# A change to a kernel

A Trainium2 kernel in raw Bass. Each change is traced through the code before it is run; then its result is given, and at the end why.

## The inputs

From the reference program:

~~~python
kernel_name = 'mk_adaln_ffn_d2_seqx_r8_19e266'
~~~

The reference program's inputs, by name, type and shape:

~~~text
x: float32 [16, 128, 128]
fside_BxSxS_0: float32 [16, 128, 128]
itok_B_18_1004: int32 [16]
itok_B_0_2: int32 [16]
L0_cond_Wq: float32 [128, 128]
L0_cond_bq: float32 [128]
L0_cond_Wk: float32 [128, 128]
L0_cond_bk: float32 [128]
L0_cond_Wv: float32 [128, 128]
L0_cond_bv: float32 [128]
L0_cond_Wo: float32 [128, 128]
L0_cond_bo: float32 [128]
L0_cond_b_prev: float32 [1, 1, 128]
L0_cond_b_self: float32 [1, 1, 128]
L0_ffn_gate_w: float32 [128, 24]
L0_ffn_gate_b: float32 [24]
L0_ffn_w1: float32 [24, 128, 512]
L0_ffn_b1: float32 [24, 512]
L0_ffn_w2: float32 [24, 512, 128]
L0_ffn_b2: float32 [24, 128]
L1_cond_W1: float32 [128, 32]
L1_cond_b1: float32 [32]
L1_cond_v: float32 [32]
L1_ffn_gate_w: float32 [8, 128]
L1_ffn_w_gate: float32 [8, 128, 176]
L1_ffn_w_up: float32 [8, 128, 176]
L1_ffn_w_down: float32 [8, 176, 128]
L1_ffn_sw_gate: float32 [128, 352]
L1_ffn_sw_up: float32 [128, 352]
L1_ffn_sw_down: float32 [352, 128]
~~~

## The kernel

This version passes the check below. Parts that the changes do not touch are left out, as marked.

~~~python
from contextlib import ExitStack
import concourse.bass as bass
from concourse import mybir
ALU = mybir.AluOpType
ACT = mybir.ActivationFunctionType
AX_X = mybir.AxisListType.X
F32 = mybir.dt.float32
BF16 = mybir.dt.bfloat16
I32 = mybir.dt.int32
U32 = mybir.dt.uint32
P = 128
B = 16
# ... lines 13 to 17 left out
E0, F0 = 24, 512
# ... lines 19 to 21 left out
RING = 4
# ... lines 23 to 28 left out
EXTRA_MAX = B * 2
EXTRA = EXTRA_MAX + 1
YROWS = B * P * 2 + 1
# ... lines 32 to 50 left out
def attention_moe_kernel(nc, a, out, xs0_dram, ys_dram, xs1_dram, ys1_dram):
    ctx = ExitStack()
    with ctx:
        def sb(name, shape, dt=F32):
            return ctx.enter_context(nc.sbuf_tensor(name, shape, dt))
        def bank(name):
            return ctx.enter_context(nc.psum_tensor(name, [P, 512], F32))
        def sem(name):
            return ctx.enter_context(nc.semaphore(name))
# ... lines 60 to 62 left out
        before = sb("before", [P, P], BF16)
# ... lines 64 to 111 left out
        kA = sb("kA", [P, P])
        qb, prod = (sb(n, [P, P]) for n in ("qb", "prod"))
        valid = poolbias
        cself, cdiff = sb("cself", [P, 1]), sb("cdiff", [P, 1])
        qexp = [sb(f"qexp{i}", [P, H, P]) for i in range(2)]
        v_third = sb("v_third", [P, NJ, P])
        v_room = [qexp[0][:, NJ:2 * NJ, :], qexp[1][:, NJ:2 * NJ, :], v_third[:, :, :]]
        v32 = [t.rearrange("p j (a c) -> p (j a) c", c=32) for t in v_room]
        v_flat = [t.rearrange("p j c -> p (j c)") for t in v_room]
        oT = qexp[0][:, 2 * NJ:2 * NJ + 2, :].rearrange("p g q -> p (g q)")
        kexp = [t[:, 3 * NJ:4 * NJ, :] for t in qexp]
        rowmask = sb("rowmask", [P, NG])
        mx = sb("mx", [P, H])
        ntop = sb("ntop", [P, H])
        sm = sb("sm", [P, H])
        nself = [sb(f"nself{i}", [P, H]) for i in range(2)]
        y_token = sb("y_token", [P, 1])
        ws = [sb(f"ws{i}", [P, H]) for i in range(2)]
        ps = [sb(f"ps{i}", [P, NJ, P]) for i in range(2)]
        pT = [sb(f"pT{i}", [P, NJ * P]) for i in range(2)]
        den, rec = sb("den", [P, H]), sb("rec", [P, H])
        t1, t2 = sb("t1", [P, P]), sb("t2", [P, P])
        att = [sb(f"att{i}", [P, P]) for i in range(2)]
        attT = [sb(f"attT{i}", [P, P]) for i in range(2)]
        rows_all = sb("rows_all", [P, 2, B, RW])
        rows = [rows_all[:, k, :, :] for k in range(2)]
        lg = sb("lg", [P, E0])
        top8 = sb("top8", [P, 8])
        topi = sb("topi", [P, 8], U32)
        topf = sb("topf", [P, 2])
        picked = [sb(f"picked{i}", [P, E0], BF16) for i in range(2)]
        onehot = sb("onehot", [P, B, 2, E0])
        gap = sb("gap", [P, B])
        held = sb("held", [P, E0])
        rank = sb("rank", [P, E0])
        rsel = sb("rsel", [P, 2, E0])
        slotf = sb("slotf", [P, B, 2])
        slots = sb("slots", [P, B, 2], U32)
        gelu_warm = sb("gelu_warm", [P, 1])
        g1, g2, eg = sb("g1", [P, B]), sb("g2", [P, B]), sb("eg", [P, B])
        cnt, cnt4 = sb("cnt", [P, E0]), sb("cnt4", [P, E0])
        most4 = sb("most4", [P, 1])
        ntf = sb("ntf", [P, E0])
        nti = sb("nti", [P, E0], I32)
        incl = sb("incl", [P, E0])
        below, under = sb("below", [P, E0]), sb("under", [P, E0])
        ej, tj = sb("ej", [P, 1]), sb("tj", [P, 1])
        table = sb("table", [P, 2])
        pad_level = sb("pad_level", [P, 1])
        pow32 = sb("pow32", [1, RING])
        pow64 = sb("pow64", [1, RING])
        pow2048 = sb("pow2048", [1, 2])
        packed = sb("packed", [1, 2 * EXTRA_MAX])
        wordf = sb("wordf", [1, EXTRA_MAX // RING + EXTRA_MAX // 2])
        round_words = sb("round_words", [1, EXTRA_MAX // RING], I32)
        offset_words = sb("offset_words", [1, EXTRA_MAX // 2], I32)
        cnt_early, full, upto = (sb(n, [P, E0]) for n in ("cnt_early", "full", "upto"))
        turn_e, at_e, sel_e = (sb(n, [P, E0]) for n in ("turn_e", "at_e", "sel_e"))
        first_e, late_e = sb("first_e", [P, 1]), sb("late_e", [P, 1])
        packed_e = sb("packed_e", [1, E0])
        wordf_e = sb("wordf_e", [1, E0 // RING])
        order_words = sb("order_words", [1, E0 // RING], I32)
        of_ej, cj, over = sb("of_ej", [P, E0]), sb("cj", [P, 1]), sb("over", [P, 1])
        spread = sb("spread", [P, P], BF16)
# ... lines 176 to 182 stand in the diff
        w1 = [sb(f"w1_{r}", [P, F0 + C0]) for r in ring]
        w2_all = sb("w2_all", [P, E0, C0 * P])
        xT = [sb(f"xT{i}", [P, P]) for i in range(2)]
        hT = [sb(f"hT{i}", [P, C0, P]) for i in range(2)]
        yb = [sb(f"yb{r}", [P, P]) for r in ring]
        w2_r = [t[:, :, :].rearrange("p j k -> p (j k)") for t in ps] + [t[:, :] for t in pT]
        b2_r = [t[:, :] for t in att + attT]
        y12 = [qexp[0][:, 2 * BLK * i:2 * BLK * (i + 1), :].rearrange("p (b k) d -> p b k d", k=2) for i in range(2)]
        mix1, mix2, ms, pe_ = (qexp[1][:, BLK * i:BLK * (i + 1), :] for i in range(4))
        xr = [sb(f"xr{i}", [P, BLK, P]) for i in range(2)]
        yy = [qexp[i // 2][:, 2 * BLK * (i % 2):2 * BLK * (i % 2 + 1), :].rearrange("p (b k) d -> p b k d", k=2) for i in range(NB)]
        late = w2_all[:, :, :].rearrange("p e f -> p (e f)")
        part = lambda n, m=1: late[:, W * n:W * (n + m)]
        x2 = part(0, 4).rearrange("p (b d) -> p b d", b=B)
        x2T = [part(4), part(23)]
        th = sb("th", [A1, W])
        nm = sb("nm", [P, BLK])
        psum_ = sb("psum_", [P, BLK])
        sc_, rs_ = sb("sc_", [P, BLK]), sb("rs_", [P, BLK])
        pn = part(5).rearrange("p (b d) -> p b d", b=BLK)
        pnT = part(6)
        plT = [part(n) for n in (7, 8, 14, 15)]
        fill = sb("fill", [P, RW])
        l8 = sb("l8", [P, BLK, E1])
        ls10, e10 = (sb(n, [P, BLK, E1 + 2]) for n in ("ls10", "e10"))
        z8 = sb("z8", [P, BLK])
        top1 = sb("top1", [P, BLK, 8])
        topi1 = sb("topi1", [P, BLK, 8], U32)
        topf1 = sb("topf1", [P, BLK, 2])
        oh1 = sb("oh1", [P, BLK, 2, E1])
        pickb = sb("pickb", [P, BLK, E1], BF16)
        held1 = sb("held1", [P, NB + 1, E1])
        region1 = sb("region1", [P, E1])
        rank1 = sb("rank1", [P, BLK, E1])
        rsel1 = sb("rsel1", [P, BLK, 2, E1])
        placef1 = sb("placef1", [P, 2 * BLK])
        places1 = sb("places1", [P, B, 2], U32)
        s8, r8 = sb("s8", [P, BLK]), sb("r8", [P, BLK])
        gs1 = sb("gs1", [P, BLK, 2])
        nti1 = sb("nti1", [P, NB, E1], I32)
        ntf1 = sb("ntf1", [P, NB, E1])
        under_level = sb("under_level", [P, LEVELS1, E1])
        at_level, past1, under1 = (sb(n, [P, LEVELS1]) for n in ("at_level", "past1", "under1"))
        lev1, base1, turn1 = (sb(n, [P, 1]) for n in ("lev1", "base1", "turn1"))
        alive1, prefix1, sel1 = (sb(n, [P, E1]) for n in ("alive1", "prefix1", "sel1"))
        table1 = sb("table1", [P, 2])
        most1 = sb("most1", [P, NB - 1])
        upto1 = sb("upto1", [P, NB - 1, E1])
        bound1 = sb("bound1", [P, NB - 1])
        bounds1 = sb("bounds1", [P, NB - 1], I32)
        spare = aux[:, B * P:(B + E0) * P]
        words1 = sb("words1", [1, TILES1 // 8], I32)
        place1 = sb("place1", [1, WORDS1], I32)
        pow8 = sb("pow8", [1, 8])
        pow256 = sb("pow256", [1, 3])
        scaled1 = sb("scaled1", [1, 3 * WORDS1])
        wordp1 = sb("wordp1", [1, WORDS1])
        wordf1 = sb("wordf1", [1, TILES1 // 8])
        sg = [part(9 + i) for i in range(2)]
        hsh = [part(11 + c) for c in range(NS1)]
        xt1 = [late[:, 16 * W + RW * r:16 * W + RW * (r + 1)] for r in range(RING1)]
        yb1 = [late[:, 16 * W + RW * RING1 + P * r:16 * W + RW * RING1 + P * (r + 1)] for r in range(RING1)]
        xT1 = [part(22)[:, P * i:P * (i + 1)] for i in range(2)]
        ht1 = [spare[:, 1024 + 256 * i:1280 + 256 * i] for i in range(2)]
        hT1 = [spare[:, 1536 + 256 * i:1792 + 256 * i] for i in range(2)]
        sg1 = [spare[:, 2048 + 256 * i:2048 + 256 * i + F1] for i in range(2)]
        w_att = sem("w_att")
        w_rest = sem("w_rest")
        w_l1 = sem("w_l1")
        pool_const = sem("pool_const")
        dve_const = sem("dve_const")
        cb_in_ps = sem("cb_in_ps")
        cb_ready = sem("cb_ready")
        wog_ready = sem("wog_ready")
        s_in = [sem(f"s_in{i}") for i in range(2)]
        t_in_ps = sem("t_in_ps")
        a_in_ps = sem("a_in_ps")
        qb_ready = sem("qb_ready")
        t1_ready = sem("t1_ready")
        mid_in_ps = sem("mid_in_ps")
        mid_read = sem("mid_read")
        z_in_ps = sem("z_in_ps")
        kqv_in_ps = sem("kqv_in_ps")
        kT_ready = sem("kT_ready")
        kA_ready = sem("kA_ready")
        rows_masked = sem("rows_masked")
        prod_ready = sem("prod_ready")
        qexp_pool = sem("qexp_pool")
        v_ready = sem("v_ready")
        shift_ready = sem("shift_ready")
        ws_ready = sem("ws_ready")
        top_ready = sem("top_ready")
        oT_ready = sem("oT_ready")
        v_zeroed = sem("v_zeroed")
        kexp_ready = sem("kexp_ready")
        exp_done = sem("exp_done")
        pT_in_ps = sem("pT_in_ps")
        pT_ready = sem("pT_ready")
        pv_done = sem("pv_done")
        att_ready = sem("att_ready")
        att_in_ps = sem("att_in_ps")
        attT_ready = sem("attT_ready")
        q_in_ps = sem("q_in_ps")
        a_ready = sem("a_ready")
        picks_ready = sem("picks_ready")
        slots_ready = sem("slots_ready")
        slots_cast = sem("slots_cast")
# ... lines 290 to 296 stand in the diff
        chain_o = sem("chain_o")
        firsts_filled = sem("firsts_filled")
        lg_ready = sem("lg_ready")
        xa_ready = sem("xa_ready")
        chain_q = sem("chain_q")
        chain_n = sem("chain_n")
        chain_m = sem("chain_m")
        chain_l = sem("chain_l")
        chain_r = sem("chain_r")
        chain_t = sem("chain_t")
        chain_c = sem("chain_c")
        carried = sem("carried")
        chain_x = sem("chain_x")
        chain_b = sem("chain_b")
        table_ready = sem("table_ready")
        table_in_ps = sem("table_in_ps")
        plan_ready = sem("plan_ready")
        gap_exp = sem("gap_exp")
        biases_in = sem("biases_in")
        w2_in = sem("w2_in")
        tile_in = [sem(f"tile_in{r}") for r in ring]
        xT_in_ps = sem("xT_in_ps")
        xT_ready = sem("xT_ready")
        hid_in_ps = sem("hid_in_ps")
        gelu_done = sem("gelu_done")
        y_ready = sem("y_ready")
        weights_kept = sem("weights_kept")
        y_out = [sem(f"y_out{r}") for r in ring]
        y12_in = [sem(f"y12_in{i}") for i in range(2)]
        xr_in = [sem(f"xr_in{i}") for i in range(2)]
        x2_ready = sem("x2_ready")
        x2T_in_ps = sem("x2T_in_ps")
        x2T_ready = sem("x2T_ready")
        th_in_ps = sem("th_in_ps")
        th_done = sem("th_done")
        bend_in_ps = sem("bend_in_ps")
        bend_ready = sem("bend_ready")
        pool_exp = sem("pool_exp")
        pn_ready = sem("pn_ready")
        pn_in_ps = sem("pn_in_ps")
        pnT_ready = sem("pnT_ready")
        pl_in_ps = sem("pl_in_ps")
        plT_ready = sem("plT_ready")
        ro_in_ps = sem("ro_in_ps")
        ro_ready = sem("ro_ready")
        lg1_in_ps = sem("lg1_in_ps")
        ls_ready = sem("ls_ready")
        e_done = sem("e_done")
        picks1_ready = sem("picks1_ready")
        rank1_in_ps = sem("rank1_in_ps")
        places_ready = sem("places_ready")
        gates1_ready = sem("gates1_ready")
        gu_in_ps = sem("gu_in_ps")
        silu_done = sem("silu_done")
        hsh_ready = sem("hsh_ready")
        out_acc = sem("out_acc")
        shared_in = sem("shared_in")
        filled = sem("filled")
        ht1_zero = sem("ht1_zero")
        rows_sent = sem("rows_sent")
        plan1_ready = sem("plan1_ready")
        xt1_in = [sem(f"xt1_in{r}") for r in range(RING1)]
        xT1_in_ps = sem("xT1_in_ps")
        xT1_ready = sem("xT1_ready")
# ... lines 361 to 391 left out
        def place(g, t):
# ... lines 393 to 404 left out
        def carry(eng):
            eng.sem_inc(carried, 1)
        def clamped(value, most):
            return nc.s_assert_within(value, 0, most, skip_runtime_bounds_check_because="the table's entries are clamped to this on the chip")
        def round_word(eng, n):
            return eng.value_load(round_words[0:1, bass.ds(n, 1)], min_val=0, max_val=32 ** RING - 1)
# ... lines 411 to 418 left out
        def _(sp):
# ... lines 420 to 453 left out
            def load_y12(k):
                sp.dma_start(y12[k % 2], ys_dram[1:YROWS, :].rearrange("(b t k) d -> t b k d", t=P, k=2)[:, BLK * k:BLK * (k + 1), :, :]).then_inc(y12_in[k % 2], 16)
            def load_w1(r, e):
                sp.dma_start(w1[r][:, :], w1_d[bass.ds(e, 1)].rearrange("o d f -> (o d) f")).then_inc(tile_in[r], 16)
# ... lines 458 to 464 left out
            for n in range(E0 // RING):
                if n > 0:
                    word = order_word(sp, n)
                for r in ring:
                    j, e = RING * n + r, of_order(word, r)
                    late = (word // (64 ** r * 32)) % 2
                    if n > 0:
                        sp.wait_ge(xT_ready, j - RING + 1)
                    sp.wait_ge(lists_full, late + 1)
                    sp.dma_start(xt[r][:, :], xs0_m[bass.ds(e * RUNS0, 1)].rearrange("o p d -> (o p) d")).then_inc(xt_in[r], 16)
# ... lines 475 to 481 left out
            with sp.Fori(0, nr) as n:
                experts = round_word(sp, n)
                offsets = [sp.value_load(offset_words[0:1, bass.ds(2 * n + h, 1)], min_val=0, max_val=2048 ** 2 - 1) for h in range(2)]
                for r in ring:
# ... lines 486 to 488 left out
                    sp.wait_ge(xT_ready, E0 - RING + 1 + j)
                    sp.dma_start(xt[r][:, :], xs0_dram[bass.ds(e * REGION0 + row, P), :]).then_inc(xt_in[r], 16)
                    sp.wait_ge(gelu_done, C0 * (E0 - RING + 1 + j))
                    load_w1(r, e)
            sp.wait_ge(xT_ready, E0 - RING + 1 + RING * nr)
            sp.dma_start(xt[0][:, :], xs0_m[0]).then_inc(xt_in[0], 16)
            for r in ring:
                sp.wait_ge(y_out[r], whole)
            load_y12(0)
            for r in ring:
                sp.wait_ge(y_out[r], 16 * (E0 // RING) + 16 * nr)
# ... lines 500 to 508 left out
            for j in range(TILES1):
# ... lines 510 to 515 left out
                sp.dma_start(xt1[r][:, :], xs1_j[bass.ds(m, 1)].rearrange("o p d -> (o p) d")).then_inc(xt1_in[r], 16)
# ... lines 517 to 533 left out
        def _(pool):
# ... lines 535 to 553 left out
            done(g.memset(before[:, :], 1.0))
            done(select(before[:, :], ALU.is_gt, [[1, P]], 0, -1, 0.0))
            done(g.iota(iota_e[:, :], pattern=[[1, E0]], base=0, channel_multiplier=0, allow_small_or_imprecise_dtypes=True))
            done(g.iota(region_of[:, :], pattern=[[REGION0, E0]], base=0, channel_multiplier=0, allow_small_or_imprecise_dtypes=True))
            done(g.iota(held[:, :], pattern=[[REGION0, E0]], base=0, channel_multiplier=0, allow_small_or_imprecise_dtypes=True))
            done(g.memset(ones_e[:, :], 1.0))
            done(g.memset(fill[:, :], 0.0))
            done(g.iota(fill[:, P:P + 1].bitcast(U32), pattern=[[0, 1]], base=YS1 + 1, channel_multiplier=1))
            assert steps[0] == CONSTS
            def second_layer_constants(i):
                if i == 0:
                    done(g.memset(prebias[:, :], 0.0))
                    done(select(prebias[:, :], ALU.is_ge, [[-1, P]], 0, 1, -BIG))
                    done(g.memset(postbias[:, :], 0.0))
                    done(select(postbias[:, :], ALU.is_ge, [[1, P]], 0, -1, -BIG))
                    done(g.memset(clozebias[:, :], 0.0))
                    done(select(clozebias[:, :], ALU.not_equal, [[-1, P]], 0, 1, -BIG))
                if i == 1:
                    for k in range(2):
                        done(g.iota(rows[k][:, :, P:P + 1].bitcast(U32), pattern=[[2 * P, B], [0, 1]], base=k + 1, channel_multiplier=2))
                    done(g.memset(rows_all[:, :, :, P + 1:P + 2], 0.0))
                    for t in range(RING):
                        done(g.memset(pow32[0:1, t:t + 1], float(32 ** t)))
                        done(g.memset(pow64[0:1, t:t + 1], float(64 ** t)))
                    done(g.memset(pow2048[0:1, 0:1], 1.0))
                    done(g.memset(pow2048[0:1, 1:2], 2048.0))
                    for t in range(8):
                        done(g.memset(pow8[0:1, t:t + 1], float(8 ** t)))
                    for t in range(3):
                        done(g.memset(pow256[0:1, t:t + 1], float(256 ** t)))
                    done(g.iota(region1[:, :], pattern=[[REGION, E1]], base=0, channel_multiplier=0, allow_small_or_imprecise_dtypes=True))
                    done(g.iota(held1[:, 0, :], pattern=[[REGION, E1]], base=0, channel_multiplier=0, allow_small_or_imprecise_dtypes=True))
                    assert steps[0] == ALL_CONSTS
            def expand(b):
                if b == 0:
                    pool.wait_ge(rows_masked, 1)
                    pool.wait_ge(chain_c, HEADS_MASKED)
                atleast(pool, a_in_ps, 4 * (b - 1))
                if b > 0:
                    pool.wait_ge(kA_ready, b + 1)
                    g.tensor_tensor(kexp[b % 2], kA[:, :].unsqueeze(1).broadcast_to([P, NG, P]),
                                    rowmask[:, :].unsqueeze(2).broadcast_to([P, NG, P]), ALU.mult).then_inc(kexp_ready, 1)
                pool.wait_ge(qb_ready, b + 1)
                g.tensor_tensor(qexp[b % 2][:, 0:NJ, :], qb[:, :].unsqueeze(1).broadcast_to([P, NJ, P]),
                                headmask[:, :].unsqueeze(2).broadcast_to([P, NJ, P]), ALU.mult).then_inc(qexp_pool, 1)
            def send_tokens(b):
                pool.wait_ge(slots_ready, b + 1)
                g.tensor_copy(slots[:, b, :], slotf[:, b, :]).then_inc(slots_cast, 1)
                pool.wait_ge(slots_cast, b + 1)
                pool.wait_ge(a_ready, b + 1)
                if b == 0:
                    pool.wait_ge(firsts_filled, 16)
                for k in range(2):
                    g.indirect_dma_start(xs0_dram, bass.IndirectOffsetOnAxis(ap=slots[:, b, k:k + 1], axis=0),
                                         rows[k][:, b, :], None).then_inc(scattered_early if b < EARLY else scattered_late, 16)
            pool.sem_inc(lists_full, 1)
            for i in range(1, STEPS + 1):
                if active(i, 7):
                    send_tokens(i - 7)
                if active(i, 1):
                    expand(i - 1)
                second_layer_constants(i - 1)
            pool.wait_ge(scattered_late, 32 * (B - EARLY))
            pool.sem_inc(lists_full, 1)
# ... lines 618 to 626 stand in the diff
                pool.wait_ge(y_ready, e + 1)
# ... lines 628 to 644 stand in the diff
                pool.wait_ge(gates1_ready, k + 1)
                for t in range(BLK):
                    b = BLK * k + t
                    for s in range(2):
                        g.indirect_dma_start(xs1_dram, bass.IndirectOffsetOnAxis(ap=places1[:, b, s:s + 1], axis=0),
                                             rows[s][:, b, :], None).then_inc(rows_sent, 16)
            add_residual(2)
            add_residual(3)
            for k in range(NB):
                send_rows(k)
            for j in range(TILES1):
                r = j % RING1
                pool.wait_ge(yb1_ready, j + 1)
                pool.wait_ge(xt1_in[r], 16 * (j // RING1 + 1))
                g.indirect_dma_start(ys1_dram, bass.IndirectOffsetOnAxis(ap=xt1[r][:, P:P + 1].bitcast(U32), axis=0),
                                     yb1[r][:, :], None, bounds_check=YS1, oob_is_err=False).then_inc(y1_sent[r], 16)
        @block.tensor
        def _(pe):
            pe.wait_ge(w_att, 16 * 2)
            pe.wait_ge(pool_const, FIRST_CONSTS)
            for n, (w, c) in enumerate(((wk, 0), (wk, 1), (wq, 1))):
                mm_ = pe.matmul(psY[:, n:n + 1], w, cols[:, c:c + 1], start=True, stop=True)
            mm_.then_inc(cb_in_ps, 1)
            def scores(b, g):
                if not 0 <= b < B:
                    return
                if g == 0:
                    pe.wait_ge(qexp_pool, b + 1)
                    pe.wait_ge(kexp_ready, b + 1)
                atleast(pe, exp_done, 4 * b + (g - 1))
                pe.matmul(psA[g % 2][:, :], qexp[b % 2][:, g, :], kexp[b % 2].rearrange("p g k -> p (g k)"), start=True, stop=True).then_inc(a_in_ps, 1)
            def turned_weights(b, g):
                if not 0 <= b < B:
                    return
                pe.wait_ge(exp_done, 4 * b + (g + 1))
                atleast(pe, pT_ready, 4 * b + (g - 1))
                for j in range(NJ):
                    m = pe.transpose(psT[g % 2][:, j * P:(j + 1) * P], ps[g % 2][:, j, :], ident[:, :])
                m.then_inc(pT_in_ps, 1)
            def weighted_values(b, g):
                if not 0 <= b < B:
                    return
                pe.wait_ge(pT_ready, 4 * b + (g + 1))
                if g == 0:
                    pe.wait_ge(v_ready, b + 1)
                    atleast(pe, oT_ready, b)
                a, o = g // 2, g % 2
                for t in range(NG):
                    at = 32 * place(g, t) - 16 * o
                    m = pe.matmul(psO[32 * t:32 * (t + 1), a * P:(a + 1) * P], v_flat[b % 3][:, at:at + 32],
                                  pT[g % 2][:, t * P:(t + 1) * P], start=(o == 0), stop=(o == 1))
                m.then_inc(pv_done, 1)
            words0 = []
            for i in range(1, STEPS):
                new = xfT[(i - 1) % 2]
                scores(i - 2, 0)
                turned_weights(i - 3, 2)
                weighted_values(i - 3, 1)
                if active(i, 1):
                    if i == 1:
                        pe.wait_ge(dve_const, 2)
                    pe.wait_ge(s_in[(i - 1) % 2], 16 * ((i - 1) // 2 + 1))
                    atleast(pe, v_ready, i - 1)
                    atleast(pe, attT_ready, i - 4)
# ... lines 709 to 765 left out
                elif active(i, 3):
# ... lines 767 to 784 left out
            def up(j, r, n, first):
                pe.wait_ge(tile_in[r], 16 * (n + 1))
                pe.wait_ge(xT_ready, j + 1)
# ... lines 788 to 796 left out
            def w2_ordered(j):
                e = of_order(words0[j // RING], j % RING)
                return lambda c: w2_all[:, bass.ds(e, 1), c * P:(c + 1) * P].rearrange("p o d -> p (o d)")
            def down_extra(j, r):
                pe.wait_ge(weights_kept, 2 * j + 3)
# ... lines 802 to 804 left out
            for j in range(E0):
# ... lines 806 to 811 left out
                if j == TABLE_TILE:
                    pe.wait_ge(table_ready, 1)
                    pe.wait_ge(y_ready, TABLE_TILE - 1)
# ... lines 815 to 819 left out
                if j > 0:
                    if j >= 3:
                        pe.wait_ge(y_ready, j - 2)
                    down(j - 1, (j - 1) % RING, w2_ordered(j - 1))
            nr = pe.value_load(rounds[0:1, 0:1], min_val=EXTRA_MIN // RING, max_val=EXTRA_MAX // RING)
            first_extra = E0 // RING
            def extra(j, r, n):
                up(E0 + j, r, n + first_extra, False)
                transpose_tile(E0 + 1 + j, (r + 1) % RING, n + first_extra + (r + 1) // RING)
                pe.wait_ge(y_ready, E0 - 2 + j)
# ... lines 830 to 839 left out
            pe.wait_ge(y_ready, E0 - 2 + nr * RING)
# ... lines 841 to 908 left out
            pe.wait_ge(y_ready, E0 + nr * RING)
# ... lines 910 to 970 left out
            def up1(j):
# ... lines 972 to 975 left out
                pe.matmul(banks[2 + j % 2][:, 0:2 * F1], xT1[j % 2][:, :], wgu1[:, bass.ds(e, 1), :].rearrange("p o f -> p (o f)"),
# ... lines 977 to 984 left out
            def down1(j):
# ... lines 986 to 990 left out
                pe.matmul(y, hT1[j % 2][:, 0:P], wda1[:, bass.ds(e, 1), :].rearrange("p o d -> p (o d)"), start=True, stop=False)
                pe.matmul(y, hT1[j % 2][:, P:2 * P], wdb1[:, bass.ds(e, 1), :].rearrange("p o d -> p (o d)"), start=False, stop=True).then_inc(y1_in_ps, 1)
# ... lines 993 to 1005 left out
        def _(act):
# ... lines 1007 to 1009 left out
            def weights(b, g):
# ... lines 1011 to 1014 left out
                for t in range(NG):
                    h = place(g, t)
# ... lines 1017 to 1173 left out
        def _(dve):
# ... lines 1175 to 1334 left out
                    dve.wait_ge(kA_ready, 1)
                    v.tensor_tensor(kexp[0], kA[:, :].unsqueeze(1).broadcast_to([P, NG, P]),
                                    rowmask[:, :].unsqueeze(2).broadcast_to([P, NG, P]), ALU.mult).then_inc(kexp_ready, 1)
                below_maximum(i - 2, 2)
                if active(i, 6):
                    cr.join()
                    cr.link(v.tensor_tensor(rsel[:, :, :], onehot[:, i - 6, :, :], rank[:, :].unsqueeze(1).broadcast_to([P, 2, E0]), ALU.mult))
                    v.tensor_reduce(slotf[:, i - 6, :], rsel[:, :, :], AX_X, ALU.add).then_inc(slots_ready, 1)
                    if i - 6 == BLK - 1:
                        cc.add(v.tensor_tensor(cnt4[:, :], held[:, :], region_of[:, :], ALU.subtract))
                below_maximum(i - 2, 3)
                if active(i, 2):
                    atleast(dve, ws_ready, i - 2)
                    dve.wait_ge(top_ready, 4 * (i - 1))
                    v.tensor_tensor(sm[:, :], ntop[:, :], nself[i % 2][:, :], ALU.subtract).then_inc(shift_ready, 1)
                if i == EARLY + 5:
                    find_order()
                if 2 * i < B:
                    valid_keys(2 * i)
                    cc.join()
                if 2 * i == B:
                    types_constants()
                if i == 1:
                    dve.wait_ge(pool_const, CONSTS)
            ct = Chain(chain_t, 60)
            ct.start(0)
            cr.start(B - 1)
            cr.k = 3
            cr.join()
            def plan(piece):
                if piece == 0:
                    ct.link(v.tensor_tensor(cnt[:, :], held[:, :], region_of[:, :], ALU.subtract))
                    ct.link(v.tensor_scalar(nti[:, :], cnt[:, :], -1.0, None, ALU.add))
                    ct.link(v.tensor_scalar(nti[:, :], nti[:, :], 7, None, ALU.arith_shift_right))
                    ct.link(v.tensor_scalar(ntf[:, :], nti[:, :], 0.0, None, ALU.max))
                    ct.add(v.tensor_tensor_scan(incl[:, :], ones_e[:, :], ntf[:, :], 0.0, ALU.mult, ALU.add))
                if piece == 1:
                    ct.join()
                    ct.link(v.tensor_scalar(below[:, :], incl[:, :], iota_p[:, 0:1], None, ALU.is_le))
                    ct.add(v.tensor_reduce(ej[:, :], below[:, :], AX_X, ALU.add))
                    ct.link(v.tensor_tensor(under[:, :], below[:, :], incl[:, :], ALU.mult))
                    ct.add(v.tensor_reduce(tj[:, :], under[:, :], AX_X, ALU.max))
                if piece == 2:
                    ct.join()
                    ct.add(v.scalar_tensor_tensor(out=of_ej[:, :], in0=iota_e[:, :], scalar=ej[:, 0:1], in1=cnt[:, :], op0=ALU.is_equal, op1=ALU.mult))
                    ct.link(v.scalar_tensor_tensor(out=tj[:, :], in0=iota_p[:, :], scalar=1.0, in1=tj[:, :], op0=ALU.add, op1=ALU.subtract))
                    ct.add(v.tensor_reduce(cj[:, :], of_ej[:, :], AX_X, ALU.add))
                    ct.add(v.tensor_scalar(table[:, 0:1], ej[:, :], float(E0 - 1), None, ALU.min))
                    ct.add(v.tensor_scalar(tj[:, :], tj[:, :], float(P), None, ALU.mult))
                if piece == 3:
                    ct.join()
                    ct.link(v.scalar_tensor_tensor(out=over[:, :], in0=tj[:, :], scalar=float(P), in1=cj[:, :], op0=ALU.add, op1=ALU.subtract))
                    ct.link(v.tensor_scalar(over[:, :], over[:, :], 0.0, float(P), ALU.max, ALU.min))
                    ct.add(v.tensor_scalar(spread[:, :], ident[:, :], over[:, 0:1], None, ALU.mult))
                    ct.link(v.tensor_tensor(tj[:, :], tj[:, :], over[:, :], ALU.subtract))
                    ct.add(v.tensor_scalar(pad_level[:, :], ej[:, :], float(E0), float((B - 1) * P), ALU.is_lt, ALU.mult))
                    ct.join()
                    ct.link(v.tensor_tensor(table[:, 1:2], tj[:, :], pad_level[:, :], ALU.min))
                    ct.add(v.tensor_scalar(table[:, 1:2], table[:, 1:2], 0.0, None, ALU.max))
                    ct.join()
                    v.engine_nop().then_inc(table_ready, 1)
            def take_xT(j, r, n, known):
                dve.wait_ge(xt_in[r], 16 * (n + 1))
                place = xt[r][:, P:P + 1].bitcast(U32)
# ... lines 1399 to 1407 stand in the diff
                v.tensor_copy(xT[r % 2][:, :], banks[5 - r % 2][:, 0:P]).then_inc(xT_ready, 1)
            def take_y(j, r, n, b2):
                dve.wait_ge(t_in_ps, j + 1)
                atleast(dve, y_out[r], 16 * n)
                v.tensor_tensor(yb[r][:, :], banks[6 + r % 2][:, 0:P], b2, ALU.add).then_inc(y_ready, 1)
            def b2_ordered(j):
                e = of_order(words0[j // RING], j % RING)
                return b2_all[:, bass.ds(e, 1), :].rearrange("p o d -> p (o d)")
            def read_table():
                dve.wait_ge(table_in_ps, 1)
                cc.join()
                ct.add(v.tensor_scalar(masks[:, :], banks[7][:, 2 * P:2 * P + EXTRA], iota_p[:, 0:1], DROP, ALU.is_gt, ALU.mult))
                ct.add(v.tensor_tensor(packed[:, 0:EXTRA_MAX].rearrange("p (n r) -> p n r", r=RING), banks[7][0:1, 0:EXTRA_MAX].rearrange("p (n r) -> p n r", r=RING),
                                       pow32[:, :].unsqueeze(1).broadcast_to([1, EXTRA_MAX // RING, RING]), ALU.mult))
                ct.link(v.tensor_tensor(packed[:, EXTRA_MAX:].rearrange("p (n r) -> p n r", r=2), banks[7][0:1, P:P + EXTRA_MAX].rearrange("p (n r) -> p n r", r=2),
                                        pow2048[:, :].unsqueeze(1).broadcast_to([1, EXTRA_MAX // 2, 2]), ALU.mult))
                ct.add(v.tensor_reduce(wordf[:, 0:EXTRA_MAX // RING], packed[:, 0:EXTRA_MAX].rearrange("p (n r) -> p n r", r=RING), AX_X, ALU.add))
                ct.link(v.tensor_reduce(wordf[:, EXTRA_MAX // RING:], packed[:, EXTRA_MAX:].rearrange("p (n r) -> p n r", r=2), AX_X, ALU.add))
                ct.add(v.tensor_copy(round_words[:, :], wordf[:, 0:EXTRA_MAX // RING]))
                ct.add(v.tensor_copy(offset_words[:, :], wordf[:, EXTRA_MAX // RING:]))
                ct.link(v.tensor_reduce(most4[:, :], cnt4[:, :], AX_X, ALU.max))
                ct.add(v.tensor_scalar(nti[:, 0:1], incl[:, E0 - 1:E0], float(RING - 1), None, ALU.add))
                ct.link(v.tensor_scalar(most4[:, :], most4[:, :], float(P), 16.0, ALU.is_gt, ALU.mult))
                ct.link(v.tensor_scalar(rounds[:, 0:1], nti[:, 0:1], 2, None, ALU.arith_shift_right))
                ct.link(v.tensor_copy(rounds_f[:, 0:1], rounds[:, 0:1]))
                ct.link(v.tensor_tensor(rounds_f[:, 1:2], rounds_f[:, 0:1], most4[:, :], ALU.mult))
                ct.link(v.tensor_scalar(rounds[:, 1:2], rounds_f[:, 1:2], 16.0 * E0 / RING, None, ALU.add))
                v.engine_nop().then_inc(plan_ready, 1)
            def gates():
                dve.wait_ge(gap_exp, 1)
                ct.link(v.tensor_scalar(g1[:, :], eg[:, :], 1.0, None, ALU.add))
                ct.link(v.reciprocal(g1[:, :], g1[:, :]))
                ct.link(v.tensor_tensor(g2[:, :], g1[:, :], eg[:, :], ALU.mult))
            across = lambda t: t[:, :].unsqueeze(1).broadcast_to([P, BLK, P])
            along = lambda t, k: t[:, BLK * k:BLK * (k + 1)].unsqueeze(2).broadcast_to([P, BLK, P])
            cb = Chain(chain_b, 5 * NB + 1)
            def pool_bias(n):
                k, stage = n // 5, n % 5
                t, m = poolbias[:, BLK * k:BLK * (k + 1), :], term[:, BLK * k:BLK * (k + 1), :]
                cb.join()
                if stage == 0:
                    cb.add(v.tensor_tensor(t, across(prebias), along(is_pre, k), ALU.mult))
                if stage == 1:
                    cb.add(v.tensor_tensor(m, across(postbias), along(is_post, k), ALU.mult))
                if stage == 3:
                    cb.add(v.tensor_tensor(m, across(clozebias), along(is_cloze, k), ALU.mult))
                if stage in (2, 4):
                    cb.add(v.tensor_tensor(t, t, m, ALU.add))
            dve.wait_ge(biases_in, 16)
            dve.wait_ge(pool_const, ALL_CONSTS)
            words0 = []
            take_xT(0, 0, 0, True)
            for j in range(E0):
                take_xT(j + 1, (j + 1) % RING, (j + 1) // RING, True)
                if j % RING == 0:
                    words0.append(order_word(dve, j // RING))
                if j == TABLE_TILE:
                    read_table()
                if j == TABLE_TILE + 1:
                    gates()
                if j > 0:
                    take_y(j - 1, (j - 1) % RING, (j - 1) // RING, b2_ordered(j - 1))
                if j < 4:
                    plan(j)
                else:
                    pool_bias(j - 4)
# ... lines 1474 to 1479 stand in the diff
                v.tensor_copy(w2_r[r], w2_all[:, bass.ds(e, 1), :].rearrange("p o f -> p (o f)")).then_inc(weights_kept, 1)
                v.tensor_copy(b2_r[r], b2_all[:, bass.ds(e, 1), :].rearrange("p o d -> p (o d)")).then_inc(weights_kept, 1)
            def extra_y(n, r):
                dve.wait_ge(weights_kept, 2 * (RING * n + r + 2))
                take_y(E0 + RING * n + r, r, n + first_extra, b2_r[r])
            dve.sem_inc(weights_kept, 2)
            extra_xT(0, 0)
            word = dve.value_load(round_words[0:1, 0:1], min_val=0, max_val=32 ** RING - 1)
            keep_weights(word, 0)
            take_y(E0 - 1, (E0 - 1) % RING, (E0 - 1) // RING, b2_ordered(E0 - 1))
            for r in range(1, RING):
                extra_xT(0, r)
                keep_weights(word, r)
                extra_y(0, r - 1)
            with dve.Fori(1, nr) as n:
                extra_xT(n, 0)
                word = round_word(dve, n)
                keep_weights(word, 0)
                extra_y(n - 1, RING - 1)
                for r in range(1, RING):
                    extra_xT(n, r)
                    keep_weights(word, r)
                    extra_y(n, r - 1)
            extra_y(nr - 1, RING - 1)
            cx = Chain(chain_x, 1000)
            def mixing(k):
                blk = slice(BLK * k, BLK * (k + 1))
                dve.wait_ge(y12_in[k % 2], 16 * (k // 2 + 1))
                dve.wait_ge(xa_ready, k + 1)
                for t in range(BLK):
                    b = BLK * k + t
                    cx.add(v.scalar_tensor_tensor(out=mix1[:, t, :], in0=y12[k % 2][:, t, 0, :], scalar=g1[:, b:b + 1], in1=xr[k % 2][:, t, :],
                                                  op0=ALU.mult, op1=ALU.add))
                cx.join()
                for t in range(BLK):
                    b = BLK * k + t
                    m = v.scalar_tensor_tensor(out=x2[:, b, :], in0=y12[k % 2][:, t, 1, :], scalar=g2[:, b:b + 1], in1=mix1[:, t, :],
                                               op0=ALU.mult, op1=ALU.add)
                m.then_inc(x2_ready, 1)
            def bend(k):
                dve.wait_ge(bend_in_ps, k + 1)
                if k >= 1:
                    dve.wait_ge(pool_exp, k)
                blk = slice(BLK * k, BLK * (k + 1))
                cx.link(v.tensor_tensor(ms[:, :, :], ps_chain[k % 2][:, :].rearrange("p (b l) -> p b l", b=BLK), poolbias[:, blk, :], ALU.add))
                v.tensor_reduce(nm[:, :], ms[:, :, :], AX_X, ALU.max, negate=True).then_inc(bend_ready, 1)
            def weigh(k):
                dve.wait_ge(pool_exp, k + 1)
                if k >= 1:
                    dve.wait_ge(pn_in_ps, k)
                blk = slice(BLK * k, BLK * (k + 1))
                cx.link(v.tensor_tensor(sc_[:, :], psum_[:, :], count[:, blk], ALU.mult))
                cx.link(v.reciprocal(rs_[:, :], sc_[:, :]))
                v.tensor_tensor(pn[:, :, :], pe_[:, :, :], rs_[:, :].unsqueeze(2).broadcast_to([P, BLK, P]), ALU.mult).then_inc(pn_ready, 1)
            def choose(k):
                dve.wait_ge(lg1_in_ps, k + 1)
                if k >= 1:
                    dve.wait_ge(e_done, k)
                    dve.wait_ge(rank1_in_ps, k)
                cx.link(v.tensor_copy(l8[:, :, :].rearrange("p b e -> p (b e)"), ps_chain[k % 2][:, 0:BLK * E1]))
                for t in range(BLK):
                    cx.add(v.max(top1[:, t, :], l8[:, t, :]))
                cx.join()
                for t in range(BLK):
                    cx.add(v.max_index(topi1[:, t, :], top1[:, t, :], l8[:, t, :]))
                v.tensor_tensor(ls10[:, :, E1:E1 + 2], top1[:, :, 0:2], top1[:, :, 0:1].broadcast_to([P, BLK, 2]), ALU.subtract)
                v.tensor_tensor(ls10[:, :, 0:E1], l8[:, :, :], top1[:, :, 0:1].broadcast_to([P, BLK, E1]), ALU.subtract).then_inc(ls_ready, 1)
                cx.join()
                cx.link(v.tensor_copy(topf1[:, :, :], topi1[:, :, 0:2]))
                for n in range(2):
                    cx.add(v.tensor_tensor(oh1[:, :, n, :], iota_e[:, 0:E1].unsqueeze(1).broadcast_to([P, BLK, E1]),
# ... lines 1551 to 1709 left out
def kernel(**inputs):
# ... lines 1711 to 1744 left out
    ys = nc.dram_tensor("layer0_outputs", (YROWS, P), F32, kind="Internal").ap()
# ... lines 1746 to 1750 left out
~~~

## The check

Each version is built for the chip and then run in the instruction-level simulator with its race detector on. The run must end, and the outputs must be finite and agree with the reference within bounds. A version can fail by a data race, a semaphore race, a deadlock, NaN or inf, wrong values, a read of memory that it has not written, or a refusal by the build. The simulator fills memory that was never written with NaN and refuses most reads of bytes that still belong to an earlier tile. The race detector takes semaphore waits and drains, with what follows from them, as order. Queue order serves between TensorE's matmuls and transposes, except in the row-tile case below; on another engine it does not order a compute instruction's write after an earlier compute instruction's read, whatever the distance. It also counts as data races, when nothing orders them, two engines on one PSUM bank and 32-partition quadrant, reads included; two matmuls from different row tiles of one tiling mode into one bank and quadrant; and two Pool instructions in which different Q7 cores both read or both write the same 16 partitions, the cores being counted from each operand's start partition. A wait on an engine's compute instruction covers its earlier compute instructions. Most reads of SBUF or PSUM bytes last written under another tensor's name are refused, padding included.

## Change 1, to the kernel above

~~~diff
--- before.py
+++ after.py
@@ -176,7 +176,7 @@
         masks = sb("masks", [P, EXTRA], U32)
         rounds_f = sb("rounds_f", [P, 2])
         rounds = sb("rounds", [P, 2], I32)
-        idx = sb("idx", [P, E0 + EXTRA], U32)
+        idx = sb("idx", [P, E0], U32)
         row_r = [sb(f"row_r{r}", [P, 1], U32) for r in range(RING)]
         ring = range(RING)
         xt = [sb(f"xt{r}", [P, RW]) for r in ring]
@@ -290,7 +290,7 @@
         scattered_early = sem("scattered_early")
         scattered_late = sem("scattered_late")
         lists_full = sem("lists_full")
-        copied = sem("copied")
+        rows_used = sem("rows_used")
         xt_in = [sem(f"xt_in{r}") for r in range(RING)]
         order_found = sem("order_found")
         order_ready = sem("order_ready")
@@ -618,9 +618,9 @@
             def add_residual(k):
                 pool.wait_ge(xr_in[k % 2], 16 * (k // 2 + 1))
                 g.tensor_tensor(xr[k % 2][:, :, :], xr[k % 2][:, :, :], rows[0][:, BLK * k:BLK * (k + 1), 0:P], ALU.add).then_inc(xa_ready, 1)
-            def send_results(at, r):
+            def send_results(at, r, used=None):
                 g.indirect_dma_start(ys_dram, bass.IndirectOffsetOnAxis(ap=at, axis=0), yb[r][:, :], None,
-                                     bounds_check=YROWS - 1, oob_is_err=False).then_inc(y_out[r], 16)
+                                     bounds_check=YROWS - 1, oob_is_err=False, engine_sem=used).then_inc(y_out[r], 16)
             add_residual(0)
             add_residual(1)
             for e in range(E0):
@@ -628,17 +628,11 @@
                 send_results(idx[:, e:e + 1], e % RING)
             pool.wait_ge(plan_ready, 1)
             nr = pool.value_load(rounds[0:1, 0:1], min_val=EXTRA_MIN // RING, max_val=EXTRA_MAX // RING)
-            g.tensor_copy(row_r[0][:, :], idx[:, E0:E0 + 1]).then_inc(copied, 1)
             with pool.Fori(0, nr) as n:
                 for r in ring:
-                    j = RING * n + r
-                    pool.wait_ge(y_ready, E0 + 1 + j)
-                    pool.wait_ge(copied, j + 1)
+                    pool.wait_ge(y_ready, E0 + 1 + RING * n + r)
                     carry(pool)
-                    send_results(row_r[r][:, 0:1], r)
-                    q = (r + 1) % RING
-                    pool.wait_ge(y_out[q], 16 * (E0 // RING + n + (r + 1) // RING))
-                    g.tensor_copy(row_r[q][:, :], idx[:, bass.ds(j + E0 + 1, 1)]).then_inc(copied, 1)
+                    send_results(row_r[r][:, 0:1], r, rows_used)
             def send_rows(k):
                 pool.wait_ge(ro_ready, k + 1)
                 pool.wait_ge(places_ready, k + 1)
@@ -1399,9 +1393,9 @@
                 if known and j < E0:
                     v.tensor_copy(idx[:, j:j + 1], place)
                 elif known:
-                    v.tensor_tensor(idx[:, j:j + 1], place, masks[:, j - E0:j - E0 + 1], ALU.bitwise_or)
+                    v.tensor_tensor(row_r[r][:, :], place, masks[:, j - E0:j - E0 + 1], ALU.bitwise_or)
                 else:
-                    v.tensor_tensor(idx[:, bass.ds(j, 1)], place, masks[:, bass.ds(j - E0, 1)], ALU.bitwise_or)
+                    v.tensor_tensor(row_r[r][:, :], place, masks[:, bass.ds(j - E0, 1)], ALU.bitwise_or)
                 dve.wait_ge(xT_in_ps, j + 1)
                 if not known or j >= 2:
                     dve.wait_ge(hid_in_ps, C0 * (j - 1))
@@ -1474,6 +1468,10 @@
             nr = dve.value_load(rounds[0:1, 0:1], min_val=EXTRA_MIN // RING, max_val=EXTRA_MAX // RING)
             first_extra = E0 // RING
             def extra_xT(n, r):
+                if r == RING - 1:
+                    dve.wait_ge(rows_used, RING * n + 1)
+                elif not isinstance(n, int):
+                    dve.wait_ge(rows_used, RING * (n - 1) + r + 2)
                 take_xT(E0 + 1 + RING * n + r, (r + 1) % RING, n + first_extra + (r + 1) // RING, False)
             def keep_weights(word, r):
                 e = of_round(word, r)
~~~

### Trace

1. The hunks, in order.
 - `idx` shrinks from `E0 + EXTRA` = 24 + 33 = 57 columns to 24.
 - Semaphore `copied` is replaced by `rows_used`.
 - `send_results` gains `used=None`, passed on as `engine_sem=used`.
 - Pool's extra loop, with the line before it, loses both `tensor_copy` instructions into `row_r`, the `copied` wait and the `y_out[q]` wait. Its sends now pass `rows_used`.
 - `take_xT` on the Vector engine writes `row_r[r]` in place of `idx` columns from 24 up.
 - `extra_xT` gains waits on `rows_used`.

2. Bounds of `idx`. `take_xT` writes `idx[:, j:j + 1]` only under `known and j < E0`, so columns 0 to 23. Pool reads `idx[:, e:e + 1]` for e in 0 to 23. Every access fits, and the printed code has no other reader. SBUF use falls by 132 bytes per partition.

3. Who writes `row_r` before the first send? With k as the extra tile's number, the main loop at j = 23 calls `take_xT(24, 24 % 4 = 0, 6, True)`. That reaches the `elif known` branch and writes `row_r[0]` from `place` and `masks[:, 0:1]`. Tiles k = 1, 2, 3 come from `extra_xT(0, 0..2)`, which pass slots (r + 1) % 4 = 1, 2, 3. `extra_xT(0, 3)` passes slot 0 for k = 4. Pool sends k = 4n + r from `row_r[r]`, and since E0 = 24 is a multiple of 4 both sides use slot k % 4. All 128 partitions of the one column are written, under the right name.

4. Are the operands legal? The output is a `[P, 1]` U32 SBUF tile, like the former `idx` column. The inputs, `xt[r][:, P:P+1].bitcast(U32)` and a `masks` column, are unchanged. A bitwise OR passes raw bits exactly, as the Trainium skill's page on DVE scalar operands and raw-bit mode states. The sent index therefore keeps its value, including one pushed out of bounds by `DROP`.

5. Does Pool see the write of `row_r` now that `copied` is gone? Pool waits `y_ready >= E0 + 1 + k`. The matching increment sits on the `take_y` instruction for tile E0 + k. For k = 0 the Vector order is `take_xT(24)`, later `extra_y(0, 0)`. For k = 1 it is `extra_xT(0, 0)`, then `extra_y(0, 1)` two trips of r later. For k = 4 it is `extra_xT(0, 3)`, then `extra_y(1, 0)` in the next round. The row write always precedes that increment on the Vector queue, and a wait on an instruction covers its earlier ones. The read after write is closed by `y_ready`.

6. Can the Vector engine overwrite a row that Pool still needs? Call `extra_xT(n, r)` writes k = 4n + r + 1. The slot's previous user is k - 4, and its send is number k - 3 = 4(n - 1) + r + 2.
 - For symbolic n and r < 3 the wait is `RING * (n - 1) + r + 2`, an exact match.
 - For r = 3 it is `RING * n + 1`, and 4(n - 1) + 5 = 4n + 1 matches too.
 - For n = 0 and r = 0 to 2 the slot has no earlier user, and the `isinstance` branch skips the wait.
 - In a middle round, n = 2, r = 0 writes k = 9 into slot 1 and waits for 6, that is sends 0 to 5 issued. Send 5 was slot 1's previous one.
 - At the last call, n = nr - 1, r = 3, k = 4nr goes to slot 0 after count 4(nr - 1) + 1, which covers send 4(nr - 1).

 The counts are exact.

7. Does the engine's increment mean the index has been consumed? The send is a software-generated DMA: the Trainium skill's DMA page says GpSimd cores compute the descriptors and append them to a ring before an SDMA engine moves bytes. The indices are thus needed while descriptors are generated, and the payload `yb[r]` is needed until `y_out`. An `engine_sem` on the Pool instruction marks the first event. The Trainium skill does not say how this argument is modelled, so this remains a residual uncertainty; nothing printed shows it signalling before the index read.

8. Is `yb[r]` still protected without Pool's `y_out[q]` wait? `take_y` does `atleast(dve, y_out[r], 16 * n)` with n = 6 + round for extra tiles. Before overwriting slot 0 for k = 4, n = 7 requires 112 = 16 * 7, the six main sends and send k = 0. The removed wait guarded `row_r[q]`, whose replacement is step 6.

9. Can the increments on `y_out[r]` now be ambiguous? Each slot's next send follows its `y_ready`, which follows the full `y_out` count of the slot's former send. One send per semaphore is in flight. At most four scatters overlap, the number the main loop already allows.

10. Does the new wait close a cycle? Pool's send k needs only `y_ready` from `extra_y` for k, so that must precede the waiting call on the Vector queue.
 - `extra_xT(0, 3)` needs send 0; `extra_y(0, 0)` ran at r = 1.
 - `extra_xT(n, 0)` needs send 4(n - 1) + 1; `extra_y(n - 1, 1)` ran in the former round at r = 2.
 - `extra_xT(n, 1)` needs send 4(n - 1) + 2; `extra_y(n - 1, 2)` ran at r = 3.
 - `extra_xT(n, 2)` needs send 4(n - 1) + 3; `extra_y(n - 1, 3)` ran just after `extra_xT(n, 0)`.
 - `extra_xT(n, 3)` needs send 4n; `extra_y(n, 0)` ran at r = 1.

 Each needed result is already issued, so no cycle forms.

11. `rows_used` has a single source, Pool's in-order loop sends, each taken as one count. The main loop's sends pass `None` and add nothing. It is never cleared in the printed lines, so a wait is met only by the intended send. `carry(pool)` still runs once per trip, as before.

12. Weighing: the riskiest access is the Vector engine's overwrite of `row_r[r]` after Pool's indirect send read it. `dve.wait_ge(rows_used, RING * (n - 1) + r + 2)` and its r = 3 form close it with exact counts, and `y_ready` closes the opposite direction. What is left is how `engine_sem` is counted and seen by the race detector. The forecast is a pass.

Verdict before the run: it passes the check (chance of passing: 82 in 100).

### Result

The version failed with a data race.

~~~text
RaceCondition: Single-core race (core 0)
WRITE(row_r0) without proper synchronization with prior op READ(row_r0) that updates y_out0 to 112, but this WRITE only waited on y_out0 >= 96.
Prior Instruction I-2102 :  PL DMACopy out=[dt.float32@layer0_outputs_set:[[128, 4097], [1, 128]]] in=[dt.float32@yb0_set:[[128, 128], [1, 128]], dt.uint32@row_r0_set:[[1, 128], [1, 1]], R[Pool_val_4096_2100]] queue=qPoolDynamic mode=Copy oob_is_err=False cce_op=AluOpType.bypass single_packet=False ant_dge_precooked=False  update:S[y_out0]+=16 update:S[rows_used]++1
Current Instruction I-10177 : DVE TensorTensor wait:S[xt_in0]>=128 out=[dt.uint32@row_r0_set:[[1, 128], [1, 1]]] in=[dt.uint32@xt0_set+128:[[130, 128], [1, 1]], dt.uint32@masks_set+4:[[33, 128], [1, 1]]] op=AluOpType.bitwise_or 
~~~

## Trying a fix

The message sets the Vector engine's OR into `row_r0` against Pool's send that reads `row_r0` as its index list. The send brings `y_out0` to 112 = 16 * 7: six main sends, then extra send 0. The write has `masks_set+4` and `xt_in0>=128`, so it is tile k = 4, from `extra_xT(0, 3)`. The Vector engine's last wait on `y_out0` was 96, in `take_y` for k = 0. Its `rows_used >= 1` does count send 0, but the detector does not take this `engine_sem` increment as the end of the index read; only completion releases it. The same slip stands in the symbolic branch. A repair needs the slot's full `y_out` count before each overwrite; `extra_xT` already holds that wait, which leaves `rows_used` without use.

~~~diff
--- before.py
+++ after.py
@@ -291,5 +291,4 @@
         scattered_late = sem("scattered_late")
         lists_full = sem("lists_full")
-        rows_used = sem("rows_used")
         xt_in = [sem(f"xt_in{r}") for r in range(RING)]
         order_found = sem("order_found")
@@ -619,7 +618,7 @@
                 pool.wait_ge(xr_in[k % 2], 16 * (k // 2 + 1))
                 g.tensor_tensor(xr[k % 2][:, :, :], xr[k % 2][:, :, :], rows[0][:, BLK * k:BLK * (k + 1), 0:P], ALU.add).then_inc(xa_ready, 1)
-            def send_results(at, r, used=None):
+            def send_results(at, r):
                 g.indirect_dma_start(ys_dram, bass.IndirectOffsetOnAxis(ap=at, axis=0), yb[r][:, :], None,
-                                     bounds_check=YROWS - 1, oob_is_err=False, engine_sem=used).then_inc(y_out[r], 16)
+                                     bounds_check=YROWS - 1, oob_is_err=False).then_inc(y_out[r], 16)
             add_residual(0)
             add_residual(1)
@@ -633,5 +632,5 @@
                     pool.wait_ge(y_ready, E0 + 1 + RING * n + r)
                     carry(pool)
-                    send_results(row_r[r][:, 0:1], r, rows_used)
+                    send_results(row_r[r][:, 0:1], r)
             def send_rows(k):
                 pool.wait_ge(ro_ready, k + 1)
@@ -1469,8 +1468,6 @@
             first_extra = E0 // RING
             def extra_xT(n, r):
-                if r == RING - 1:
-                    dve.wait_ge(rows_used, RING * n + 1)
-                elif not isinstance(n, int):
-                    dve.wait_ge(rows_used, RING * (n - 1) + r + 2)
+                if r == RING - 1 or not isinstance(n, int):
+                    dve.wait_ge(y_out[(r + 1) % RING], 16 * (first_extra + n + (r + 1) // RING))
                 take_xT(E0 + 1 + RING * n + r, (r + 1) % RING, n + first_extra + (r + 1) // RING, False)
             def keep_weights(word, r):
~~~

For k = 4 the wait becomes `y_out[0] >= 16 * (6 + 0 + 1)` = 112, exactly the completion named. In later rounds it counts every earlier send of the slot, and the next send there follows this write through `y_ready`. No cycle forms: each awaited send needs an `extra_y` already issued. Pool's copies stay removed and `idx` stays at 24 columns. A hidden second fault could lie in the use of `carried`, but a pass is likely. Chance of passing: 90 in 100.

The patched version passed the check.

The run confirms that the wait on `y_out` in `extra_xT` ends the race; the patched version was not run on a chip. The try says that `extra_xT` already holds that wait, which is wrong: in change 1 its own wait was on `rows_used`, and the patch puts the wait on `y_out` in its place. `row_r` is still written directly. The patch gives up `rows_used` and the overlap of a row write with the slot's former send, by moving ahead a count that `take_y` awaits later for the same tile; only the last tile, k = 4nr, has no `take_y`. The run did not test the two branches apart, and no fault showed at `carried`.

## Why change 1 failed

The rule that decides the case comes from the message: the index read counts as part of the DMA and is ended by its `y_out` increment, which the `engine_sem` count does not replace.

Before the change, each extra tile had its own `idx` column, and Pool waited for the slot's full `y_out` before it copied a column into `row_r[q]`.

For the chip it is unclear. The Trainium skill's DMA page has GpSimd computing the descriptors, so indices may be consumed early.

The trace in hindsight. Step 7 went wrong. It saw that everything rested on `engine_sem=used`, admitted that its modelling was unknown, then closed the suspicion because "nothing printed shows it signalling before the index read". That is closure on an absence. Steps 6, 10 and 11 count correctly, but step 6 proves order only if `rows_used` marks the end of the read; step 10 concerns only deadlock. Step 12 repeats the false closure when it says that the `rows_used` waits close the overwrite of `row_r[r]`.

The printed code gave a warning. The passing kernel ran `pool.wait_ge(y_out[q], 16 * (E0 // RING + n + (r + 1) // RING))` directly before `g.tensor_copy(row_r[q][:, :], ...)`. The patched version puts the same count before the Vector engine's write. Step 8 noticed that this wait guarded `row_r[q]` and handed the duty to step 6. It also showed a full-completion wait for `yb[r]`, yet `take_y` for a tile follows that tile's row write, so that wait comes too late for the index row.

To carry over. When a wait on a DMA's completion semaphore is replaced by a wait on another signal of the same indirect DMA, check that the new signal is known to cover every access that the old wait protected, here the index read; under this checker the `engine_sem` count did not, and the completion count `y_out` did.
